# A change to a kernel

A Trainium2 kernel in raw Bass. Each change is traced through the code before it is run; then its result is given, and at the end why.

## The inputs

From the reference program:

~~~python
kernel_name = 'mk_conv_preact_d4_conv_nchw64_r2_539ff7'
~~~

The reference program's inputs, by name, type and shape:

~~~text
x: float32 [8, 32, 128, 128]
L0_conv_sigma: float32 []
L1_conv_proj_weight: float32 [32, 288]
L1_conv_proj_bias: float32 [32]
L1_conv_bn_gamma: float32 [32]
L1_conv_bn_beta: float32 [32]
L1_conv_scale_w: float32 [32, 32]
L1_conv_scale_b: float32 [32]
L2_conv_w_off: float32 [18, 32, 3, 3]
L2_conv_b_off: float32 [18]
L2_conv_gn_off_g: float32 [18]
L2_conv_gn_off_b: float32 [18]
L2_conv_w_dsc: float32 [32, 32, 9, 1]
L2_conv_b_dsc: float32 [32]
L2_conv_gn_g: float32 [32]
L2_conv_gn_b: float32 [32]
L3_conv_weight: float32 [32, 32, 3, 3]
L3_conv_bias: float32 [32]
L3_conv_offset_w: float32 [18, 32, 3, 3]
L3_conv_offset_b: float32 [18]
L3_conv_mod_w: float32 [9, 32, 3, 3]
L3_conv_mod_b: float32 [9]
~~~

## The kernel

This version passes the check below. Parts that the changes do not touch are left out, as marked.

~~~python
from contextlib import ExitStack
import concourse.bass as bass
from concourse import mybir
F32 = mybir.dt.float32
I32 = mybir.dt.int32
U32 = mybir.dt.uint32
ALU = mybir.AluOpType
ACT = mybir.ActivationFunctionType
AX = mybir.AxisListType
B, C, H, W = 8, 32, 128, 128
P = 128
GI = P // C
NG = B // GI
PX = H * W
BANK = 512
# ... lines 16 to 21 left out
    def sb(self, name, shape, dt=F32):
        return self.ctx.enter_context(self.nc.sbuf_tensor(f"{self.tag}_{name}", shape, dt))
    def ps(self, name, shape=(P, BANK), dt=F32):
        return self.ctx.enter_context(self.nc.psum_tensor(f"{self.tag}_{name}", list(shape), dt))
    def sem(self, name):
        self.sems.append(self.nc.alloc_semaphore(f"{self.tag}_{name}"))
        return self.sems[-1]
# ... lines 29 to 34 left out
def blur(nc, x, sigma, x1):
    NB = 16
# ... lines 37 to 39 left out
    SLOTS = 4
# ... lines 41 to 44 left out
    with ExitStack() as ctx:
        s = Space(nc, ctx, "blur")
        xs = [s.sb(f"x{i}", [P, NB, W]) for i in range(SLOTS)]
        cen = [s.sb(f"centred{i}", [P, NB, W]) for i in range(2)]
        st = [s.sb(f"stats{i}", [P, NB, 6]) for i in range(2)]
        mv = [s.sb(f"mean_var{i}", [P, NB, 2]) for i in range(2)]
        mean = [s.sb(f"mean{i}", [P, NB]) for i in range(2)]
        d = s.sb("d", [P, NB])
        e = s.sb("e", [P, NB])
        std = s.sb("std", [P, NB])
        rstd = [s.sb(f"rstd{i}", [P, NB]) for i in range(2)]
        half = s.sb("half", [P, Q, BANK])
        mean_w = s.sb("mean_w", [P, P])
        band = s.sb("band", [P, P])
        dist = s.sb("dist", [P, P])
        term = s.sb("term", [P, P])
        sg = s.sb("sigma", [P, 1])
        rs = s.sb("rsigma", [P, 1])
        ax = s.sb("ax", [P, K])
        ax2 = s.sb("ax2", [P, K])
        g = s.sb("g", [P, K])
        gs = s.sb("gsum", [P, 1])
        eps = s.sb("eps", [P, 1])
        p_stat = s.ps("stat", [P, 2, 2, NB])
        p_half = [s.ps(f"half{i}") for i in range(2)]
        p_out = [s.ps(f"out{i}") for i in range(Q)]
        sigma_in = s.sem("sigma_in")
        iota_done = s.sem("iota_done")
        chain = s.sem("vector_chain")
        exp_in = s.sem("exp_in")
        exp_done = s.sem("exp_done")
        consts = s.sem("constants_ready")
        loaded = [s.sem(f"loaded{i}") for i in range(SLOTS)]
        stored = [s.sem(f"stored{i}") for i in range(SLOTS)]
        rows_measured = s.sem("rows_measured")
        aggregate_go = s.sem("aggregate_go")
        mv_ready = s.sem("mv_ready")
        mean_ready = s.sem("mean_ready")
        mean_kept = s.sem("mean_kept")
        spread_step = s.sem("spread_step")
        spread_ready = s.sem("spread_ready")
        var_ready = s.sem("var_ready")
        std_ready = s.sem("std_ready")
        rstd_ready = s.sem("rstd_ready")
        centred = s.sem("centred")
        half_ready = s.sem("half_ready")
        half_copied = s.sem("half_copied")
        out_ready = s.sem("out_ready")
        out_used = s.sem("out_used")
        x1_ready = s.sem("x1_ready")
        block = ctx.enter_context(nc.Block())
        @block.sync
        def _(sp):
            sp.dma_start(sg[:, :], bass.AP(tensor=sigma.tensor, offset=0, ap=[[0, P], [1, 1]])).then_inc(sigma_in, 16)
            def load(t, slot):
                sp.dma_start(xs[slot][:, :, :], x_v[:, bass.ds(t * NB, NB), :]).then_inc(loaded[slot], 16)
            def store(t, slot):
                sp.wait_ge(x1_ready, t + 1)
                sp.dma_start(x1_v[:, bass.ds(t * NB, NB), :], xs[slot][:, :, :]).then_inc(stored[slot], 16)
            for t in range(SLOTS):
                load(t, t)
            for t in range(CH):
                store(t, t % SLOTS)
                if t + SLOTS < CH:
                    sp.wait_ge(stored[t % SLOTS], (t // SLOTS + 1) * 16)
                    load(t + SLOTS, t % SLOTS)
            for slot in range(SLOTS):
                sp.wait_ge(stored[slot], CH // SLOTS * 16)
        def in_fours(eng, body):
            for t in range(SLOTS):
                body(t, t, t, False)
            with eng.Fori(1, CH // SLOTS - 1) as i:
                for slot in range(SLOTS):
                    body(i * SLOTS + slot, slot, SLOTS, False)
            for slot in range(SLOTS):
                body(CH - SLOTS + slot, slot, SLOTS, slot == SLOTS - 1)
        @block.gpsimd
        def _(pool):
            pool.iota(dist[:, :], pattern=[[1, P]], base=0, channel_multiplier=-1,
                      allow_small_or_imprecise_dtypes=True).then_inc(iota_done, 1)
# ... lines 125 to 131 stand in the diff
                                   ALU.subtract).then_inc(centred, 1)
            in_fours(pool, centre)
        @block.scalar
        def _(act):
            act.wait_ge(exp_in, 1)
            act.activation(g[:, :], ax2[:, :], ACT.Exp, scale=-0.5).then_inc(exp_done, 1)
            def root(t, first):
                act.wait_ge(var_ready, t + 1)
                if not first:
                    act.wait_ge(rstd_ready, t)
                act.activation(std[:, :], p_stat[:, 1, 0, :], ACT.Sqrt, bias=eps[:, :]).then_inc(std_ready, 1)
            root(0, True)
            def chunk(t, slot, before, last):
                for q in range(Q):
                    act.wait_ge(half_ready, t * Q + q + 1)
                    if before >= 1:
                        act.wait_ge(out_ready, (t - 1) * Q + q + 1)
                    act.activation(half[:, q, :], p_half[q % 2][:, :], ACT.Copy).then_inc(half_copied, 1)
                if not last:
                    root(t + 1, False)
            in_fours(act, chunk)
        @block.vector
        def _(dve):
            n = [0]
            def link(ins):
                n[0] += 1
                ins.then_inc(chain, 1)
                dve.wait_ge(chain, n[0])
            dve.memset(mean_w[:, :], 1.0 / H)
            dve.memset(eps[:, :], GN_EPS)
            dve.wait_ge(sigma_in, 16)
            link(dve.tensor_scalar(rs[:, :], sg[:, :], -1.0, None, ALU.mult))
            link(dve.tensor_tensor(rs[:, :], rs[:, :], sg[:, :], ALU.max))
            link(dve.tensor_scalar(rs[:, :], rs[:, :], 1e-6, None, ALU.add))
            link(dve.reciprocal(rs[:, :], rs[:, :]))
            dve.wait_ge(iota_done, 2)
            link(dve.tensor_scalar(ax[:, :], ax[:, :], rs[:, :], None, ALU.mult))
            dve.tensor_tensor(ax2[:, :], ax[:, :], ax[:, :], ALU.mult).then_inc(exp_in, 1)
            dve.wait_ge(exp_done, 1)
            for _ in range(2):
                link(dve.tensor_reduce(gs[:, :], g[:, :], AX.X, ALU.add))
                link(dve.reciprocal(gs[:, :], gs[:, :]))
                link(dve.tensor_scalar(g[:, :], g[:, :], gs[:, :], None, ALU.mult))
            link(dve.tensor_scalar(band[:, :], dist[:, :], float(-R), g[:, 0:1], ALU.is_equal, ALU.mult))
            for k in range(1, K):
                link(dve.tensor_scalar(term[:, :], dist[:, :], float(k - R), g[:, k:k + 1], ALU.is_equal, ALU.mult))
                ins = dve.tensor_tensor(band[:, :], band[:, :], term[:, :], ALU.add)
                if k < K - 1:
                    link(ins)
            ins.then_inc(consts, 1)
            def measure(t, slot, before):
                dve.wait_ge(loaded[slot], (t // SLOTS) * 16 + 16)
                for n in range(NB):
                    ins = dve.bn_stats(st[slot % 2][:, n, :], xs[slot][:, n, :])
                ins.then_inc(rows_measured, 1)
                dve.wait_ge(rows_measured, t + 1)
                dve.sem_inc(aggregate_go, 1)
                for n in range(NB):
                    ins = dve.bn_aggr(mv[slot % 2][:, n, :], st[slot % 2][:, n, :])
                ins.then_inc(mv_ready, 1)
            def spread(t, slot, before):
                dve.wait_ge(mean_ready, t + 1)
                if before >= 2:
                    dve.wait_ge(centred, t - 1)
                dve.tensor_copy(mean[slot % 2][:, :], p_stat[:, 0, slot % 2, :]).then_inc(mean_kept, 1)
                dve.wait_ge(mean_kept, t + 1)
                dve.wait_ge(mv_ready, t + 1)
                dve.tensor_tensor(d[:, :], mv[slot % 2][:, :, 0], mean[slot % 2][:, :], ALU.subtract).then_inc(spread_step, 1)
                dve.wait_ge(spread_step, t * 2 + 1)
                dve.tensor_tensor(d[:, :], d[:, :], d[:, :], ALU.mult).then_inc(spread_step, 1)
                dve.wait_ge(spread_step, t * 2 + 2)
                if before >= 1:
                    dve.wait_ge(var_ready, t)
                dve.tensor_tensor(e[:, :], d[:, :], mv[slot % 2][:, :, 1], ALU.add).then_inc(spread_ready, 1)
            def invert(t, slot):
                dve.wait_ge(std_ready, t + 1)
                dve.reciprocal(rstd[slot % 2][:, :], std[:, :]).then_inc(rstd_ready, 1)
            def finish(t, slot):
                dve.wait_ge(rstd_ready, t + 1)
                for q in range(Q):
# ... lines 212 to 231 left out
        def _(pe):
# ... lines 233 to 236 left out
            def row_spread(t, first):
                pe.wait_ge(spread_ready, t + 1)
# ... lines 239 to 400 left out
PAD = 4
# ... lines 402 to 404 left out
def make_tables(nc, k):
    with ExitStack() as ctx:
# ... lines 407 to 412 left out
        half = s.sb("half", [P, 1])
# ... lines 414 to 445 left out
        def _(dve):
# ... lines 447 to 451 left out
            def divide(x, by, steps, quotient, remainder):
                v = whole[:, 0:steps]
                link(dve.tensor_scalar(v, stair[:, 0:steps], -float(by), x, ALU.mult, ALU.add))
# ... lines 455 to 488 left out
            for i, (by, steps, rows) in enumerate(((7, 4, 28), (3, 10, 24))):
                divide(rest[:, :], by, steps, number[:, :], low[i][:, :])
# ... lines 491 to 514 left out
class RowConv:
    NI = H // 4
    UI = BANK // W
    NU = NI // UI
# ... lines 519 to 521 left out
    def __init__(self, s, xn, top, left, w):
        self.xn, self.top, self.left, self.w = xn, top, left, w
        self.rows = [[s.sb(f"{n}{i}", [P, self.NI, W + 2]) for i in range(2)] for n in ("low", "high")]
# ... lines 525 to 527 left out
    def bank(self, b, u):
        return self.acc[(b * self.NU + u) % self.BANKS]
    def move(self, eng, copy, moved, share, b, u=None):
        for (high, q), after in share:
# ... lines 532 to 536 left out
            copy(self.rows[high][b % 2][C * q:C * q + C, :, :],
                 self.xn[C * b:C * b + C, r0:r0 + 4 * self.NI - 3:4, self.left - 1:self.left + W + 1]).then_inc(moved, 1)
# ... lines 539 to 541 left out
    def convolve(self, pe, b, u):
        for dx in range(3):
            for high in range(2):
                ins = pe.matmul(self.bank(b, u)[2 * C * high:2 * C * (high + 1), :], self.w[:, dx, :],
                                self.rows[high][b % 2][:, u * self.UI:(u + 1) * self.UI, dx:dx + W], start=(dx == 0), stop=(dx == 2))
# ... lines 547 to 549 left out
def gate_conv(nc, k, x1):
    NI = H // 4
    UI = BANK // W
    NU = NI // UI
    BANKS = 4
    SLOTS = 4
    HALF = P // 2
    with ExitStack() as ctx:
        s = Space(nc, ctx, "gateconv")
        low = [s.sb(f"low{i}", [P, NI, W + 2]) for i in range(SLOTS)]
        high = [s.sb(f"high{i}", [P, NI, W + 2]) for i in range(2)]
        w = [s.sb(f"w{i}", [P, 3, 2 * C]) for i in range(2)]
        st = [s.sb(f"stats{i}", [P, NU, 6]) for i in range(2)]
# ... lines 563 to 612 left out
        def _(sp):
            for n in range(B):
# ... lines 615 to 619 left out
                sp.dma_start(low[slot][0:C, 1:NI, 1:W + 1], x1[n, :, 3:H - 1:4, :]).then_inc(loaded[slot], 16)
# ... lines 621 to 631 left out
        def _(pe):
# ... lines 633 to 650 left out
            for n in range(B):
# ... lines 652 to 655 left out
                for u in range(NU):
# ... lines 657 to 659 left out
                    for dx in range(3):
                        for half, t in enumerate((low[n % SLOTS], high[n % 2])):
                            ins = pe.matmul(acc[v % BANKS][HALF * half:HALF * half + HALF, :], w[n % 2][:, dx, :],
                                            t[:, u * UI:(u + 1) * UI, dx:dx + W], start=(dx == 0), stop=(dx == 2))
# ... lines 664 to 675 left out
        def _(act):
# ... lines 677 to 679 left out
            def move_lower(n):
# ... lines 681 to 684 left out
                act.activation(o[HALF:P, 0:NI - 1, :], t[0:HALF, 1:NI, :], ACT.Copy)
                act.activation(o[HALF:P, NI - 1, :], t[0:HALF, 0, :], ACT.Copy).then_inc(lower_moved, 1)
# ... lines 687 to 701 left out
        def _(dve):
# ... lines 703 to 707 left out
            def measure(n, part):
                dve.wait_ge(loaded[n % SLOTS], 80 * (n // SLOTS + 1))
                for u in range(part * NU // 2, (part + 1) * NU // 2):
                    ins = dve.bn_stats(st[n % 2][:, u, :], low[n % SLOTS][:, u * UI:(u + 1) * UI, 1:W + 1])
                ins.then_inc(rows_measured, 1)
                if part == 1:
                    dve.wait_ge(rows_measured, 2 * n + 2)
                    dve.bn_aggr(mv[:, n, :], st[n % 2][:, :, :].rearrange("p u s -> p (u s)")).then_inc(mv_ready, 1)
# ... lines 716 to 753 left out
            for n in range(B):
                for u in range(NU):
                    v = n * NU + u
                    dve.wait_ge(hid_ready, v + 1)
                    dve.bn_stats(hst[:, n, u, :], hid[v % 4][:, :]).then_inc(hid_used, 1)
# ... lines 759 to 786 left out
def gate_scale(nc, k):
    with ExitStack() as ctx:
# ... lines 789 to 801 left out
        spread_ready = s.sem("spread_ready")
# ... lines 803 to 809 left out
        def _(pe):
            pe.matmul(p_mean[:, 0:NG], k.image_mean, k.hidden[:, :, 0], start=True, stop=True).then_inc(mean_ready, 1)
            pe.wait_ge(spread_in, 1)
            pe.matmul(p_var[:, 0:NG], k.image_mean, e[:, :], start=True, stop=True).then_inc(spread_ready, 1)
# ... lines 814 to 822 left out
        def _(dve):
# ... lines 824 to 834 left out
            dve.wait_ge(spread_ready, 1)
# ... lines 836 to 843 left out
def residual(nc, k, base, inner, func, scale, bias, result, xn, g):
# ... lines 845 to 847 left out
    HALF = UR // 2
    with ExitStack() as ctx:
        s = Space(nc, ctx, f"residual{g}{func.name}")
        xg = s.sb("x", [P, H, W])
        SLOTS = 2 if inner is None else 8
        act_out = [s.sb(f"act{i}", [P, UR, W]) for i in range(SLOTS)]
        st = s.sb("stats", [P, 2 * NU, 6])
        mv = s.sb("mean_var", [P, 2])
        std = s.sb("std", [P, 1])
        coef = s.sb("coef", [P, 2])
        loaded = [s.sem(f"loaded{i}") for i in range(NU)]
        inner_loaded = [s.sem(f"inner_loaded{i}") for i in range(SLOTS)]
        chain = s.sem("vector_chain")
        act_ready = s.sem("act_ready")
        sum_ready = s.sem("sum_ready")
        stored = s.sem("stored")
        var_ready = s.sem("var_ready")
        std_ready = s.sem("std_ready")
        coef_ready = s.sem("coef_ready")
        block = ctx.enter_context(nc.Block())
        @block.sync
        def _(sp):
            for u in range(NU):
                if inner is not None and u < SLOTS:
                    sp.dma_start(act_out[u][:, :, :], inner[:, u * UR:(u + 1) * UR, :]).then_inc(inner_loaded[u], 16)
                sp.dma_start(xg[:, u * UR:(u + 1) * UR, :], base_v[:, u * UR:(u + 1) * UR, :]).then_inc(loaded[u], 16)
            if inner is not None:
                for u in range(SLOTS, NU):
                    sp.wait_ge(sum_ready, u - SLOTS + 1)
                    sp.dma_start(act_out[u % SLOTS][:, :, :], inner[:, u * UR:(u + 1) * UR, :]).then_inc(inner_loaded[u % SLOTS], 16)
        @block.gpsimd
        def _(pool):
            for r in (PAD - 1, PAD + H):
                pool.memset(xn[:, r, PAD - 1:PAD + W + 1], 0.0)
            for c in (PAD - 1, PAD + W):
                pool.memset(xn[:, PAD:PAD + H, c:c + 1], 0.0)
            for u in range(NU):
                pool.wait_ge(sum_ready, u + 1)
                pool.dma_start(result_v[:, u * UR:(u + 1) * UR, :], xg[:, u * UR:(u + 1) * UR, :]).then_inc(stored, 16)
            pool.wait_ge(stored, 16 * NU)
        @block.scalar
        def _(act):
            for u in range(NU):
                if inner is not None:
                    act.wait_ge(inner_loaded[u % SLOTS], 16 * (u // SLOTS + 1))
                    src = act_out[u % SLOTS][:, :, :]
                else:
                    act.wait_ge(loaded[u], 16)
                    if u >= 2:
                        act.wait_ge(sum_ready, u - 1)
                    src = xg[:, u * UR:(u + 1) * UR, :]
                act.activation(act_out[u % SLOTS][:, :, :], src, func, bias=bias, scale=scale).then_inc(act_ready, 1)
            act.wait_ge(var_ready, 1)
            act.activation(std[:, :], mv[:, 1:2], ACT.Sqrt, bias=k.eps[:, :]).then_inc(std_ready, 1)
            act.wait_ge(coef_ready, 1)
            act.activation(xn[:, PAD:PAD + ACT_ROWS, PAD:PAD + W], xg[:, 0:ACT_ROWS, :], ACT.Identity, bias=coef[:, 1:2], scale=coef[:, 0:1])
        @block.vector
        def _(dve):
            n = [0]
            def link(ins):
                n[0] += 1
                ins.then_inc(chain, 1)
                dve.wait_ge(chain, n[0])
            for u in range(NU):
                dve.wait_ge(loaded[u], 16)
                dve.wait_ge(act_ready, u + 1)
                v = xg[:, u * UR:(u + 1) * UR, :]
                dve.tensor_tensor(v, v, act_out[u % SLOTS][:, :, :], ALU.add).then_inc(sum_ready, 1)
                dve.wait_ge(sum_ready, u + 1)
                for i in range(2):
                    ins = dve.bn_stats(st[:, 2 * u + i, :], xg[:, u * UR + i * HALF:u * UR + (i + 1) * HALF, :].rearrange("p h w -> p (h w)"))
            link(ins)
            dve.bn_aggr(mv[:, :], st[:, :, :].rearrange("p u s -> p (u s)")).then_inc(var_ready, 1)
            dve.wait_ge(std_ready, 1)
            link(dve.reciprocal(coef[:, 0:1], std[:, :]))
            dve.scalar_tensor_tensor(coef[:, 1:2], mv[:, 0:1], -1.0, coef[:, 0:1], ALU.mult, ALU.mult).then_inc(coef_ready, 1)
            dve.wait_ge(coef_ready, 1)
            dve.tensor_scalar(xn[:, PAD + ACT_ROWS:PAD + H, PAD:PAD + W], xg[:, ACT_ROWS:H, :], coef[:, 0:1], coef[:, 1:2], ALU.mult, ALU.add)
def snake_offsets(nc, k, xn, steps, g):
    with ExitStack() as ctx:
# ... lines 928 to 934 stand in the diff
        d = s.sb("d", [P, GI])
        e = s.sb("e", [P, GI])
        std = s.sb("std", [P, GI])
        coef = s.sb("coef", [P, GI, 2])
        p_stat = s.ps("stat", [P, 2, GI])
        chain = s.sem("vector_chain")
        raw_ready = s.sem("raw_ready")
        stats_done = s.sem("stats_done")
        mean_in = s.sem("mean_in")
        mean_ready = s.sem("mean_ready")
        var_in = s.sem("var_in")
        var_ready = s.sem("var_ready")
        std_ready = s.sem("std_ready")
        coef_ready = s.sem("coef_ready")
        tanh_ready = s.sem("tanh_ready")
        stored = s.sem("stored")
        block = ctx.enter_context(nc.Block())
        @block.sync
        def _(sp):
# ... lines 954 to 960 stand in the diff
            def mean(b):
                pe.wait_ge(mean_in, b + 1)
                pe.matmul(p_stat[:, 0, b:b + 1], k.pair_mean, mv[:, b, 0:1], start=True, stop=True).then_inc(mean_ready, 1)
            def variance(b):
                pe.wait_ge(var_in, b + 1)
                pe.matmul(p_stat[:, 1, b:b + 1], k.pair_mean, e[:, b:b + 1], start=True, stop=True).then_inc(var_ready, 1)
            for b in range(GI):
                conv.wait_moved(pe, b)
                for u in range(NU):
                    if b * NU + u >= conv.BANKS:
                        pe.wait_ge(raw_ready, b * NU + u - conv.BANKS + 1)
                    conv.convolve(pe, b, u)
                    if b > 0 and u in (1, 2):
                        (mean, variance)[u - 1](b - 1)
            mean(GI - 1)
            variance(GI - 1)
        @block.scalar
        def _(act):
            def root(b):
                act.wait_ge(var_ready, b + 1)
# ... lines 981 to 996 stand in the diff
                    if b + 1 < GI:
                        conv.move(act, act_copy(act), conv.moved_act, conv.OF_ACT, b + 1, u)
            root(GI - 1)
            squash(GI - 1, 0)
            squash(GI - 1, 1)
        @block.vector
        def _(dve):
            n = [0]
            def link(ins):
                n[0] += 1
                ins.then_inc(chain, 1)
                dve.wait_ge(chain, n[0])
            def aggregate(b):
                dve.wait_ge(stats_done, (b + 1) * NU)
                dve.bn_aggr(mv[:, b, :], st[b % 2][:, :, :].rearrange("p u s -> p (u s)")).then_inc(mean_in, 1)
            def spread(b):
                c = slice(b, b + 1)
                dve.wait_ge(mean_in, b + 1)
                dve.wait_ge(mean_ready, b + 1)
                link(dve.tensor_copy(gm[:, c], p_stat[:, 0, c]))
                link(dve.tensor_tensor(d[:, c], mv[:, b, 0:1], gm[:, c], ALU.subtract))
                link(dve.tensor_tensor(d[:, c], d[:, c], d[:, c], ALU.mult))
                dve.tensor_tensor(e[:, c], d[:, c], mv[:, b, 1:2], ALU.add).then_inc(var_in, 1)
            def coefficients(b):
                c = slice(b, b + 1)
                dve.wait_ge(std_ready, b + 1)
                link(dve.reciprocal(std[:, c], std[:, c]))
                link(dve.tensor_tensor(coef[:, b, 0:1], std[:, c], k.vec('L2_conv_gn_off_g'), ALU.mult))
                link(dve.tensor_tensor(d[:, c], gm[:, c], coef[:, b, 0:1], ALU.mult))
                dve.tensor_tensor(coef[:, b, 1:2], k.vec('L2_conv_gn_off_b'), d[:, c], ALU.subtract).then_inc(coef_ready, 1)
            conv.move(dve, dve.tensor_copy, conv.moved_dve, conv.OF_DVE, 0)
            for b in range(GI):
                for u in range(NU):
                    v = b * NU + u
# ... lines 1031 to 1037 stand in the diff
            spread(GI - 1)
            coefficients(GI - 1)
SR, SW = 16, 32
NB = W // SW
NWIN = H // SR
SU = SW + 8
NT = len(SNAKE_TAPS)
NM = SU // 2
Y_CH = 9
GUARD = 8 * SR
def snake(nc, k, xn, steps, pre, g):
    NU = NWIN * NB
    NS = 5
    MS = NM // NS
    OW = 2 * SW
    NO = W // OW
    with ExitStack() as ctx:
        s = Space(nc, ctx, f"snake{g}")
        rw = [s.sb(f"rw{i}", [P, SR // 2, W]) for i in range(2)]
        hat = [s.sb(f"hat{i}", [P, GUARD + NT * SW * SR + GUARD]) for i in range(2)]
        step = s.sb("step", [P, SU, 32])
        xt = [s.sb(f"xt{i}", [P, SU, 2, C]) for i in range(2)]
        samp = [s.sb(f"samp{i}", [P, 2, NM, NT, SR]) for i in range(2)]
        ob = [s.sb(f"ob{i}", [P, SR, OW]) for i in range(2)]
        xm = s.sb("xm", [P, 2, SW // 2, SR])
        st = s.sb("stats", [P, NU, 6])
        mv = s.sb("mean_var", [P, 2])
        gm = s.sb("group_mean", [P, 1])
        d = s.sb("d", [P, 1])
        e = s.sb("e", [P, 1])
        std = s.sb("std", [P, 1])
        p_hat = s.ps("spread", [P, 4, BANK])
        p_s = [s.ps(f"s{i}", [P, 2, BANK]) for i in range(2)]
        chain = s.sem("vector_chain")
        rows_drawn = s.sem("rows_drawn")
        padded = s.sem("padded")
        loaded = [s.sem(f"loaded{i}") for i in range(2)]
        spread = s.sem("offset_spread")
        hat_ready = s.sem("hat_ready")
        steps_ready = s.sem("steps_ready")
        xt_ready = s.sem("xt_ready")
        even_kept = s.sem("even_kept")
        odd_kept = s.sem("odd_kept")
        middle_ready = s.sem("middle_ready")
        sampled = s.sem("sampled")
        samp_copied = s.sem("samp_copied")
        half_weighed = s.sem("half_weighed")
        w_done = s.sem("w_done")
        out_copied = s.sem("out_copied")
        ob_stats = s.sem("ob_stats")
        stored = [s.sem(f"stored{i}") for i in range(2)]
        mean_in = s.sem("mean_in")
        mean_ready = s.sem("mean_ready")
        var_in = s.sem("var_in")
        var_ready = s.sem("var_ready")
        std_ready = s.sem("std_ready")
        block = ctx.enter_context(nc.Block())
        def sample_at(u, i):
            return p_s[(u + (i if i < 4 else 1)) % 2]
        def weigh_at(u):
            return p_s[(u + 1) % 2]
        @block.sync
        def _(sp):
            def load(win):
                for tau, ch in ((0, 5), (1, 0)):
                    for rho in range(2):
                        r = 64 * tau + 32 * rho
                        h0 = win * SR + 8 * rho
                        sp.dma_start(rw[win % 2][r:r + 16, :, :], steps[ch:ch + 4, :, h0:h0 + 8, :].rearrange("c b h w -> (c b) h w")
                                     ).then_inc(loaded[win % 2], 16)
            sp.wait_ge(padded, 2)
            load(0)
            load(1)
            for win in range(NWIN):
                if win + 2 < NWIN:
                    sp.wait_ge(spread, 2 * NB * (win + 1))
                    load(win + 2)
                for i in range(NO):
                    sp.wait_ge(out_copied, win * NB + 2 * (i + 1))
                    sp.dma_start(pre[:, win * SR:(win + 1) * SR, i * OW:(i + 1) * OW], ob[i][:, :, :]).then_inc(stored[i], 16)
            for i in range(NO):
                sp.wait_ge(stored[i], 16 * NWIN)
# ... lines 1120 to 1239 left out
        def _(act):
# ... lines 1241 to 1249 left out
            def copy_out(u):
                win, blk = divmod(u, NB)
                act.wait_ge(w_done, u + 1)
                if blk % 2 == 0 and win >= 1:
                    act.wait_ge(stored[blk // 2], 16 * win)
# ... lines 1255 to 1272 left out
        def _(dve):
# ... lines 1274 to 1305 left out
            def stats(u):
                win, blk = divmod(u, NB)
                dve.wait_ge(out_copied, u + 1)
                dve.bn_stats(st[:, u, :], ob[blk // 2][:, :, blk % 2 * SW:(blk % 2 + 1) * SW]).then_inc(ob_stats, 1)
# ... lines 1310 to 1323 left out
            dve.bn_aggr(mv[:, :], st[:, :, :].rearrange("p u s -> p (u s)")).then_inc(mean_in, 1)
# ... lines 1325 to 1335 left out
def dcn_gather(nc, k, xn, offs, table, x3, out, g):
# ... lines 1337 to 1340 left out
    with ExitStack() as ctx:
# ... lines 1342 to 1348 left out
        stored = s.sem("stored")
# ... lines 1350 to 1372 left out
        def _(dve):
            def copy(u, first):
                dve.wait_ge(turned, u + 1)
                if not first:
                    dve.wait_ge(stored, u * (16 * GI))
# ... lines 1378 to 1380 left out
        def _(sp):
            def store(u, first):
                sp.wait_ge(tb_ready, u + 1)
                for b in range(GI):
                    sp.dma_start(table_v[b, :, bass.ds(u * UR, UR), :], tb[:, :, b * C:(b + 1) * C]).then_inc(stored, 16)
            rows(sp, NU, store)
            sp.wait_ge(stored, 16 * GI * NU)
    for part in range(2):
        gather_rows(nc, k, offs, table, x3_v, out_v, f"{g}_{part}", part * (H // 2), H // 2)
def gather_rows(nc, k, offs, table, x3_v, out_v, tag, h0, n_rows):
    K2 = 9
    with ExitStack() as ctx:
# ... lines 1393 to 1412 left out
        half = s.sb("half", [P, 2, P])
# ... lines 1414 to 1429 left out
        stored = s.sem("stored")
# ... lines 1431 to 1439 left out
        def _(sp):
            def load(h, first):
# ... lines 1442 to 1448 left out
                sp.dma_start(out_v[:, bass.ds(h + h0, 1), :].rearrange("p h w -> p (h w)"), ob[:, :]).then_inc(stored, 16)
            rows(sp, load)
            sp.wait_ge(stored, 16 * n_rows)
# ... lines 1452 to 1469 left out
        def _(dve):
# ... lines 1471 to 1516 left out
            def row_of(h, first):
# ... lines 1518 to 1538 left out
                if not first:
                    dve.wait_ge(stored, h * 16)
# ... lines 1541 to 1575 left out
def dcn_offsets(nc, k, xn, offs, g):
    with ExitStack() as ctx:
        s = Space(nc, ctx, f"dcnoff{g}")
        conv = RowConv(s, xn, PAD, PAD, k.w_off3)
        NU, UI = conv.NU, conv.UI
        HU = NU // 2
        HR = HU * UI
        cm = [s.sb(f"cm{i}", [P, HR, W]) for i in range(2)]
        sig = [s.sb(f"sig{i}", [P, HR, W]) for i in range(2)]
        mm = [s.sb(f"mm{i}", [P, UI, W]) for i in range(2)]
# ... lines 1586 to 1596 left out
        mean_kept = s.sem("mean_kept")
        far_seen = s.sem("far_seen")
        placed = s.sem("placed")
        stored = [s.sem(f"stored{i}") for i in range(2)]
# ... lines 1601 to 1606 left out
        def _(pe):
            def mean(half):
                pe.wait_ge(sig_ready, (half + 1) * HU)
                if half >= 2:
                    pe.wait_ge(mean_kept, half - 1)
                for j in range(HU):
                    ins = pe.matmul(p_mean[half % 2][32 * j:32 * j + 32, :], k.mod_mean[:, :], sig[half % 2][:, j * UI:(j + 1) * UI, :],
                                    start=True, stop=True)
                ins.then_inc(mean_ready, 1)
            for b in range(GI):
                conv.wait_moved(pe, b)
                for u in range(NU):
                    v = b * NU + u
                    if v >= conv.BANKS:
                        pe.wait_ge(sig_ready, v - conv.BANKS + 1)
                    conv.convolve(pe, b, u)
# ... lines 1623 to 1628 left out
        def _(act):
            def keep_mean(half):
# ... lines 1631 to 1633 left out
                act.activation(mm[half % 2][:, :, :].rearrange("p i w -> p (i w)"), p_mean[half % 2][:, :], ACT.Copy).then_inc(mean_kept, 1)
            conv.move(act, act_copy(act), conv.moved_act, conv.OF_ACT, 0)
            for b in range(GI):
                for u in range(NU):
                    v = b * NU + u
                    half = v // HU
                    rows = slice(u % HU * UI, (u % HU + 1) * UI)
                    act.wait_ge(conv.conv_done, v + 1)
                    if u % HU == 0 and half >= 2:
                        act.wait_ge(stored[half % 2], half // 2 * 64)
                        act.wait_ge(mean_ready, half - 1)
                    act.activation(cm[half % 2][:, rows, :].rearrange("p i w -> p (i w)"), conv.bank(b, u)[:, :], ACT.Identity,
                                   bias=k.bias3).then_inc(cm_ready, 1)
                    act.activation(sig[half % 2][:, rows, :].rearrange("p i w -> p (i w)"), conv.bank(b, u)[:, :], ACT.Sigmoid,
# ... lines 1648 to 1650 left out
                    if b + 1 < GI:
                        conv.move(act, act_copy(act), conv.moved_act, conv.OF_ACT, b + 1, u)
            keep_mean(2 * GI - 1)
        @block.gpsimd
        def _(pool):
# ... lines 1656 to 1658 left out
            for v in range(GI * NU):
                x = cm[v // HU % 2][:, v % HU * UI:(v % HU + 1) * UI, :]
                pool.wait_ge(far_seen, v + 1)
                pool.tensor_tensor(x, x, pos[:, 0:W].unsqueeze(1).to_broadcast((P, UI, W)), ALU.add).then_inc(placed, 1)
        @block.vector
        def _(dve):
            conv.move(dve, dve.tensor_copy, conv.moved_dve, conv.OF_DVE, 0)
            dve.wait_ge(columns_drawn, 1)
            dve.tensor_scalar(pos[:, :], pos[:, :], k.is_x[:, :], k.place3[:, :], ALU.mult, ALU.add).then_inc(pos_ready, 1)
            for b in range(GI):
                for u in range(NU):
                    v = b * NU + u
                    dve.wait_ge(cm_ready, v + 1)
                    dve.tensor_reduce(far[:, v:v + 1], cm[v // HU % 2][:, u % HU * UI:(u % HU + 1) * UI, :], AX.XY, ALU.max,
                                      apply_absolute_value=True).then_inc(far_seen, 1)
                    if b + 1 < GI:
                        conv.move(dve, dve.tensor_copy, conv.moved_dve, conv.OF_DVE, b + 1, u)
# ... lines 1676 to 1684 left out
        def _(sp):
            def store_mean(half):
                sp.wait_ge(mean_kept, half + 1)
                b, r0 = half // 2, half % 2 * HR
                for j in range(HU):
                    rows = slice(4 * (r0 + j * UI), 4 * (r0 + (j + 1) * UI))
                    sp.dma_start(offs[MOD, b, rows, :].rearrange("(i q) w -> q i w", q=4), mm[half % 2][32 * j:32 * j + 4, :, :]
                                 ).then_inc(mod_stored[half % 2], 16)
            for half in range(2 * GI):
                sp.wait_ge(placed, (half + 1) * HU)
                b, r0 = half // 2, half % 2 * HR
                for q in range(4):
                    sp.dma_start(offs[0:MOD, b, q::4, :][:, r0:r0 + HR, :], cm[half % 2][32 * q:32 * q + MOD, :, :]).then_inc(stored[half % 2], 16)
# ... lines 1698 to 1700 left out
            for slot in range(2):
                sp.wait_ge(stored[slot], 64 * GI)
                sp.wait_ge(mod_stored[slot], 64 * GI)
def offsets_by_row(nc, k, offs, rows, g):
    NI = H // 4
    UI = BANK // W
    NU = NI // UI
    R = 4 * UI
    with ExitStack() as ctx:
        s = Space(nc, ctx, f"offrows{g}")
        cm = [s.sb(f"cm{i}", [P, UI, W]) for i in range(2)]
# ... lines 1712 to 1717 left out
        stored = s.sem("stored")
# ... lines 1719 to 1725 left out
        def _(sp):
            sp.wait_ge(cleared, 1)
            for b in range(GI):
                for u in range(NU):
# ... lines 1730 to 1732 left out
                    for q in range(4):
                        sp.dma_start(cm[v % 2][32 * q:32 * q + OFF_CH, :, :], offs[:, b, q::4, :][:, u * UI:(u + 1) * UI, :]
                                     ).then_inc(loaded[v % 2], 16)
            for u in range(NU):
                sp.wait_ge(keep_ready, (GI - 1) * NU + u + 1)
                sp.dma_start(rows[u * R:(u + 1) * R, :, :].rearrange("h w f -> w h f"), keep[:, u * R:(u + 1) * R, :]).then_inc(stored, 16)
            sp.wait_ge(stored, NU * 16)
        @block.tensor
        def _(pe):
            for v in range(GI * NU):
# ... lines 1743 to 1745 left out
                for i in range(UI):
# ... lines 1747 to 1760 left out
def dcn_dense(nc, k, xn, offs, x3, out, g):
# ... lines 1762 to 1768 left out
    with ExitStack() as ctx:
# ... lines 1770 to 1805 left out
        stored = [s.sem(f"stored{i}") for i in range(2)]
# ... lines 1807 to 1812 left out
        def _(sp):
# ... lines 1814 to 1832 left out
            for u in range(NB4):
# ... lines 1834 to 1836 left out
                if u >= 2:
                    sp.wait_ge(stored[u % 2], u // 2 * 16)
                sp.dma_start(xr[u % 2][:, :, :], x3_v[:, 4 * u:4 * u + 4, :]).then_inc(x3_in[u % 2], 16)
                if u >= 1:
                    sp.wait_ge(out_done, u)
                    sp.dma_start(out_v[:, 4 * u - 4:4 * u, :], xr[(u - 1) % 2][:, :, :]).then_inc(stored[(u - 1) % 2], 16)
            sp.wait_ge(out_done, NB4)
            sp.dma_start(out_v[:, H - 4:H, :], xr[(NB4 - 1) % 2][:, :, :]).then_inc(stored[(NB4 - 1) % 2], 16)
            for slot in range(2):
                sp.wait_ge(stored[slot], 16 * (NB4 // 2))
# ... lines 1847 to 1880 left out
        def _(pe):
            def spread(bank, u, block_, tile, kind):
                r = slice(32 * block_, 32 * block_ + 32)
                return pe.matmul(bank[:, :], k.spread_yx[r, kind, :], cp[u % 2][r, tile, :], start=True, stop=True)
# ... lines 1885 to 2078 left out
def build(nc, a, out):
# ... lines 2080 to 2085 left out
    steps = [nc.dram_tensor(f"steps{g}", (Y_CH, GI, H, W), F32).ap() for g in range(NG)]
    table = nc.dram_tensor("table", (GI * PX, C), F32).ap()
    with ExitStack() as ctx:
# ... lines 2089 to 2096 left out
        xn = ctx.enter_context(nc.sbuf_tensor("xn", [P, HP, HP], F32))
        for g in range(NG):
            residual(nc, k, x1, None, ACT.Silu, k.gate[:, g, 0:1], k.gate[:, g, 1:2], x2, xn, g)
            snake_offsets(nc, k, xn, steps[g], g)
            snake(nc, k, xn, steps[g], pre[g], g)
# ... lines 2102 to 2118 left out
        for slot, tap in enumerate(SNAKE_TAPS):
# ... lines 2120 to 2139 left out
~~~

## The check

Each version is built for the chip and then run in the instruction-level simulator with its race detector on. The run must end, and the outputs must be finite and agree with the reference within bounds. A version can fail by a data race, a semaphore race, a deadlock, NaN or inf, wrong values, a read of memory that it has not written, or a refusal by the build. The simulator fills memory that was never written with NaN and refuses most reads of bytes that still belong to an earlier tile. The race detector takes semaphore waits and drains, with what follows from them, as order. Queue order serves between TensorE's matmuls and transposes, except in the row-tile case below; on another engine it does not order a compute instruction's write after an earlier compute instruction's read, whatever the distance. It also counts as data races, when nothing orders them, two engines on one PSUM bank and 32-partition quadrant, reads included; two matmuls from different row tiles of one tiling mode into one bank and quadrant; and two Pool instructions in which different Q7 cores both read or both write the same 16 partitions, the cores being counted from each operand's start partition. A wait on an engine's compute instruction covers its earlier compute instructions. Most reads of SBUF or PSUM bytes last written under another tensor's name are refused, padding included.

## Change 1, to the kernel above

~~~diff
--- before.py
+++ after.py
@@ -125,7 +125,7 @@
             pool.iota(ax[:, :], pattern=[[1, K]], base=-R, channel_multiplier=0,
                       allow_small_or_imprecise_dtypes=True).then_inc(iota_done, 1)
             def centre(t, slot, before, last):
-                pool.wait_ge(mean_kept, t + 1)
+                pool.wait_ge(spread_ready, t + 1)
                 if before >= 2:
                     pool.wait_ge(half_ready, (t - 1) * Q)
                 pool.tensor_tensor(cen[slot % 2][:, :, :], xs[slot][:, :, :], mean[slot % 2][:, :].unsqueeze(2).to_broadcast((P, NB, W)),
@@ -928,7 +928,7 @@
         s = Space(nc, ctx, f"snakeoff{g}")
         conv = RowConv(s, xn, PAD, PAD, k.w_off2)
         NU = conv.NU
-        raw = [s.sb(f"raw{i}", [P, conv.NI, W]) for i in range(2)]
+        raw = [s.sb(f"raw{i}", [P, conv.NI, W]) for i in range(3)]
         st = [s.sb(f"stats{i}", [P, NU, 6]) for i in range(2)]
         mv = s.sb("mean_var", [P, GI, 2])
         gm = s.sb("group_mean", [P, GI])
@@ -954,7 +954,7 @@
             for b in range(GI):
                 sp.wait_ge(tanh_ready, 2 * b + 2)
                 for q in range(4):
-                    sp.dma_start(steps[:, b, q::4, :], raw[b % 2][32 * q:32 * q + 9, :, :]).then_inc(stored, 16)
+                    sp.dma_start(steps[:, b, q::4, :], raw[b % 3][32 * q:32 * q + 9, :, :]).then_inc(stored, 16)
             sp.wait_ge(stored, 64 * GI)
         @block.tensor
         def _(pe):
@@ -981,16 +981,16 @@
                 act.activation(std[:, b:b + 1], p_stat[:, 1, b:b + 1], ACT.Sqrt, bias=k.eps[:, :]).then_inc(std_ready, 1)
             def squash(b, half):
                 act.wait_ge(coef_ready, b + 1)
-                x = raw[b % 2][:, half * (conv.NI // 2):(half + 1) * (conv.NI // 2), :]
+                x = raw[b % 3][:, half * (conv.NI // 2):(half + 1) * (conv.NI // 2), :]
                 act.activation(x, x, ACT.Tanh, bias=coef[:, b, 1:2], scale=coef[:, b, 0:1]).then_inc(tanh_ready, 1)
             conv.move(act, act_copy(act), conv.moved_act, conv.OF_ACT, 0)
             for b in range(GI):
                 for u in range(NU):
                     v = b * NU + u
                     act.wait_ge(conv.conv_done, v + 1)
-                    if b >= 2 and u == 0:
-                        act.wait_ge(stored, 64 * (b - 1))
-                    act.activation(raw[b % 2][:, u * conv.UI:(u + 1) * conv.UI, :].rearrange("p i w -> p (i w)"), conv.bank(b, u)[:, :],
+                    if b >= 3 and u == 0:
+                        act.wait_ge(stored, 64 * (b - 2))
+                    act.activation(raw[b % 3][:, u * conv.UI:(u + 1) * conv.UI, :].rearrange("p i w -> p (i w)"), conv.bank(b, u)[:, :],
                                    ACT.Identity, bias=k.vec('L2_conv_b_off')).then_inc(raw_ready, 1)
                     if b > 0 and u in (2, 3, 5):
                         (root, lambda x: squash(x, 0), lambda x: squash(x, 1))[(2, 3, 5).index(u)](b - 1)
@@ -1031,7 +1031,7 @@
                     if b > 0 and u in (1, 2):
                         (spread, coefficients)[u - 1](b - 1)
                     dve.wait_ge(raw_ready, v + 1)
-                    dve.bn_stats(st[b % 2][:, u, :], raw[b % 2][:, u * conv.UI:(u + 1) * conv.UI, :].rearrange("p i w -> p (i w)")).then_inc(stats_done, 1)
+                    dve.bn_stats(st[b % 2][:, u, :], raw[b % 3][:, u * conv.UI:(u + 1) * conv.UI, :].rearrange("p i w -> p (i w)")).then_inc(stats_done, 1)
                     if b + 1 < GI:
                         conv.move(dve, dve.tensor_copy, conv.moved_dve, conv.OF_DVE, b + 1, u)
                 aggregate(b)
~~~

### Trace

1. The diff, in order.
 - blur, Pool `centre`: the wait moves from `mean_kept` to `spread_ready`, both at t + 1. It guards `mean[slot % 2]` and `xs[slot]`.
 - snake_offsets: `raw` grows from 2 to 3 buffers of [P, 32, 128] F32.
 - SP store: source becomes `raw[b % 3]`; the semaphore is still the single `stored`.
 - ACT `squash`: `raw[b % 3]`.
 - ACT bank copy: `raw[b % 3]`; the guard becomes `b >= 3 and u == 0` with `stored >= 64 * (b - 2)`.
 - DVE `bn_stats`: reads `raw[b % 3]`; `st[b % 2]` is unchanged.

2. Blur ordering. Does `spread_ready >= t + 1` still prove that `mean` is written? In `spread(t)` DVE issues `tensor_copy(mean...)` with `mean_kept`, waits `mean_kept >= t + 1`, and later writes `e` with `.then_inc(spread_ready, 1)`. For t = 0, `spread_ready` = 1 comes after `mean_kept` = 1. For t = 5, value 6 comes after `mean_kept` = 6. The order is preserved. The `xs` data was also read by `measure(t)` after its `loaded` wait, and `spread(t)` waits `mv_ready >= t + 1`. Only DVE increments `spread_ready` here, once per t, each after the previous one.

3. Blur deadlock. Can the later wait close a cycle? `spread(t)` needs `centred >= t - 1`, so centre(t-2), which needs `spread_ready >= t - 1`; that is an older trip. It also needs `var_ready >= t`, produced by the PE's row_spread(t-1), which needs `spread_ready >= t`. On ACT, root(t-1) precedes the copies of half(t-1), so row_spread(t-1) belongs ahead of chunk t-1's banks being emptied. The PE's own order lies in lines left out, and no printed line places row_spread(t-1) behind centred(t). No cycle appears in what is printed.

4. Space. One `raw` buffer is 32 × 128 × 4 = 16384 bytes per partition, so three take 49152. RowConv rows take 4 × 32 × 130 × 4 = 66560. The small tensors: `st` 384, `mv` 32, `gm`, `d`, `e`, `std` 64, `coef` 32. Sum: 116224 beyond `xn` and the constants. The snake phase runs under the same `xn` and `k`: `rw` 8192, `hat` with NT = 8 (MS × NT × SR = 4 × 8 × 16 = 512 fills a bank of `p_s`) 34816, `step` 5120, `xt` 20480, `samp` 40960, `ob` 8192, `xm` 2048, `st` 768. That is 120576. The grown phase stays about 4 KiB below one that already fits, with NT inferred from the bank size.

5. New bytes. Who writes `raw[2]` before its reads? At b = 2 ACT writes all 128 partitions, rows `u * UI` to `(u + 1) * UI`, for u = 0..7, with UI = 4. `bn_stats` waits `raw_ready >= v + 1`, squash(2) waits `coef_ready >= 3`, and the store waits `tanh_ready >= 6`. The bytes are written under their own name first. Index agreement: writer, statistics, tanh and store all use b % 3, giving 0, 1, 2, 0 for GI = 4.

6. `st[b % 2]` at b = 2. DVE overwrites `st[0]` after aggregate(0) read it; spread(0) waits `mean_in >= 1` during b = 1, before the b = 2 writes. That closes.

7. The reuse guard, old form. At b = 2, u = 0, the old code waited `stored >= 64`. Which stores could then have incremented? SP issues the four stores of b after `tanh_ready >= 2 * b + 2`. squash(1) is issued by ACT at b = 2, u = 3 and 5, after this wait. So only b = 0's four stores, 4 × 16 = 64, could contribute, and 64 meant all four. At b = 3, 128 was likewise the whole amount issued, since squash(2) lies behind the wait.

8. The reuse guard, new form. The only trip is b = 3, u = 0, with `stored >= 64`. It must prove that b = 0's four reads of `raw[0]` are finished. By ACT program order, squash(0) was issued at b = 1, u = 3 and 5, and squash(1) at b = 2, u = 3 and 5. Both precede the wait. `tanh_ready` can therefore be 4, and SP passes `sp.wait_ge(tanh_ready, 4)` and issues b = 1's stores from `raw[1]`.

9. Is anything ordering b = 1's stores behind completion of b = 0's? SP's loop holds only the `tanh_ready` wait between them; the `stored` wait is after the loop. ACT's earlier waits are `conv_done`, `coef_ready`, `var_ready` and the hidden ones inside move; on the printed lines none names `stored`. So eight DMAs, up to 128 units, can be in flight on one semaphore at the wait for 64.

10. Can b = 1 supply part of the 64? The Trainium skill, page "DMA: Bandwidth & Descriptors", states that completion is not FIFO per issuing engine, and that with two DMAs in flight on one semaphore a wait can pass before the earlier one has landed, because the later one's engine completions fill the count. Example: three of b = 0's stores give 48, and one of b = 1's gives 16; the total is 64 without q = 3 of b = 0, which reads `raw[0][96:105]`. ACT then writes `raw[0]`. The wait can be met by different increments, and the overwrite is not proven safe.

11. Would simulated timing hide it? b = 0's stores have roughly a whole image of convolutions to finish, so values would likely come out right. The detector judges order instead. The final `stored >= 64 * GI` = 256 needs every increment and stays sound.

12. Weighing. The Pool wait is stronger than before, space fits by comparison with the snake phase, and the indices agree. The fault is the wait for 64 on a semaphore that two generations of unordered stores increment. It exists on every schedule as an ambiguous wait; the write over bytes still being read is its consequence and only possible. The forecast is a semaphore race at ACT's b = 3 wait, with a data race on `raw[0]` as the nearest alternative.

Verdict before the run: it fails with a semaphore race (chance of passing: 6 in 100).

### Result

The version failed with a semaphore race.

~~~text
SemaphoreRace: Activation (I-4617) waits for semaphore $113 snakeoff0_stored >= 64, which can be met by SP (I-4269) (incremented it to 16), SP (I-4270) (incremented it to 32), SP (I-4271) (incremented it to 48), SP (I-4272) (incremented it to 64) and also by SP (I-4271) (incremented it to 48), SP (I-4272) (incremented it to 64), SP (I-4274) (incremented it to 80), SP (I-4275) (incremented it to 96): on hardware the wait may pass after either.
~~~

## Trying a fix

Steps 8 to 10 found it: ACT's `snakeoff0_stored >= 64` wait can be met by I-4269 to I-4272, image 0's stores, or by I-4271, I-4272, I-4274 and I-4275, the last two being image 1's. A repair must count each `raw` buffer's stores on a semaphore of its own.

~~~diff
--- before.py
+++ after.py
@@ -948,5 +948,5 @@
         coef_ready = s.sem("coef_ready")
         tanh_ready = s.sem("tanh_ready")
-        stored = s.sem("stored")
+        stored = [s.sem(f"stored{i}") for i in range(3)]
         block = ctx.enter_context(nc.Block())
         @block.sync
@@ -955,6 +955,7 @@
                 sp.wait_ge(tanh_ready, 2 * b + 2)
                 for q in range(4):
-                    sp.dma_start(steps[:, b, q::4, :], raw[b % 3][32 * q:32 * q + 9, :, :]).then_inc(stored, 16)
-            sp.wait_ge(stored, 64 * GI)
+                    sp.dma_start(steps[:, b, q::4, :], raw[b % 3][32 * q:32 * q + 9, :, :]).then_inc(stored[b % 3], 16)
+            for i in range(3):
+                sp.wait_ge(stored[i], 64 * len(range(i, GI, 3)))
         @block.tensor
         def _(pe):
@@ -990,5 +991,5 @@
                     act.wait_ge(conv.conv_done, v + 1)
                     if b >= 3 and u == 0:
-                        act.wait_ge(stored, 64 * (b - 2))
+                        act.wait_ge(stored[b % 3], 64 * (b // 3))
                     act.activation(raw[b % 3][:, u * conv.UI:(u + 1) * conv.UI, :].rearrange("p i w -> p (i w)"), conv.bank(b, u)[:, :],
                                    ACT.Identity, bias=k.vec('L2_conv_b_off')).then_inc(raw_ready, 1)
~~~

At b = 3 the wait becomes `stored[0] >= 64`. Image 0's four stores give exactly 64, and image 3's stores lie behind `squash(3)`, after the wait. The final waits are 128, 64 and 64, together the old 256. Three buffers and their indices stay. Two more semaphores are needed, and the snake phase allocates more than this one. A hidden fault in the blur wait or in left-out lines is the remaining, small risk. Chance of passing: 94 in 100.

The patched version passed the check.

The run confirms that the patched version builds and passes; it was not run on a chip. The patch cures the fault: each `raw` buffer's stores now raise their own semaphore. It keeps three buffers, the relaxed reuse and the blur wait, at the price of two semaphores. The cause's "A repair must count each `raw` buffer's stores on a semaphore of its own" is too strong: an SP wait for `stored >= 64 * b` before image b's stores would also do.

## Why change 1 failed

The deciding rule is on the Trainium skill's page "DMA: Bandwidth & Descriptors": DMA completion is not FIFO per issuing engine, and two DMAs in flight on one semaphore can fill one count together. Before the change the guard came one image after the stores it covered, with squash(1) still behind it, so 64 was everything issued. A chip is exposed too; actual corruption there is not run.

The trace in hindsight. The forecast was right. Steps 7 to 10 decided it: old guard against new, both squashes ahead of the wait, eight DMAs in flight, 64 reachable by a mixture. Step 10's example mixture differs from the message's, but both are of the same kind. Step 3 leaned on left-out PE lines and step 4 on an inferred NT; the patched version keeps both the blur wait and the three `raw` buffers and passes, so those doubts are settled for the simulator and the build. The data race on `raw[0]` named as nearest alternative is a consequence of the same wait, and the patched version does not have it.

To carry over. When a buffer ring is deepened and its reuse wait relaxed by one trip, recount which DMA stores can be in flight on the shared semaphore at that wait. If a later trip's stores can help reach the value in place of an earlier one's, it no longer proves the earlier ones finished.
